# A change to a kernel

A Trainium2 kernel in raw Bass. Each change is traced through the code before it is run; then its result is given, and at the end why.

## The inputs

The reference program's inputs, by name, type and shape:

~~~text
x: float32 [64, 128, 160]
ctx_2048: float32 [64, 77, 256]
fside_S_0: float32 [128]
L0_xattn_a1_wq: float32 [160, 1280]
L0_xattn_a1_wk: float32 [160, 1280]
L0_xattn_a1_wv: float32 [160, 1280]
L0_xattn_a1_wo: float32 [1280, 160]
L0_xattn_a1_bo: float32 [160]
L0_xattn_a2_wq: float32 [160, 1280]
L0_xattn_a2_wk: float32 [256, 1280]
L0_xattn_a2_wv: float32 [256, 1280]
L0_xattn_a2_wo: float32 [1280, 160]
L0_xattn_a2_bo: float32 [160]
L0_xattn_ff_w1: float32 [160, 1280]
L0_xattn_ff_b1: float32 [1280]
L0_xattn_ff_w2: float32 [640, 160]
L0_xattn_ff_b2: float32 [160]
L0_xattn_ln1_g: float32 [160]
L0_xattn_ln1_b: float32 [160]
L0_xattn_ln2_g: float32 [160]
L0_xattn_ln2_b: float32 [160]
L0_xattn_ln3_g: float32 [160]
L0_xattn_ln3_b: float32 [160]
L1_xattn_W_q: float32 [160, 160]
L1_xattn_W_k: float32 [256, 160]
L1_xattn_W_v: float32 [256, 160]
L1_xattn_W_k_ip: float32 [256, 160]
L1_xattn_W_v_ip: float32 [256, 160]
L1_xattn_W_out: float32 [160, 160]
L1_xattn_b_out: float32 [160]
~~~

## The kernel

This version passes the check below. Parts that the changes do not touch are left out, as marked.

~~~python
import concourse.bass as bass
from concourse import mybir
from contextlib import ExitStack
def xattn_program(nc: bass.Bass, D, out: bass.AP):
    fp32 = mybir.dt.float32
    f32r = mybir.dt.float32r
    ALU = mybir.AluOpType
    ACT = mybir.ActivationFunctionType
    AX = mybir.AxisListType.X
    x_dram, ctx_dram = D["x"], D["ctx_2048"]
    B, N, C = x_dram.shape
    T, E = ctx_dram.shape[1:]
    H, DH = 20, 64
    INNER = H * DH
    FF = 4 * C
    GB = 4
    GROUPS = B // GB
    NP = H // 2
    HB = GB // 2
    HT = HB * 128
    U0 = NP * 2
    M = C - 128
    NIP = 4
    TT = T - NIP
    TS = T + NIP + 1
    D1 = C // H
    GS = TT + NIP + 1
    GV = GS + 2 * D1
    W1 = 5
    SCALE0, SCALE1 = DH ** -0.5, D1 ** -0.5
    SEM_SCALE, EPS_LN, EPS_L2 = 0.5, 1e-5, 1e-12
    K0 = [N, T]
    NL0 = 2 * U0
    F = FF // 128
    STEP = 60
    L1_SLOT = [4, 5, 7, 8, 10, 11, 13, 14, 16, 17, 22, 24, 27, 30, 33, 37, 42, 47, 50, 53]
    LAST_L1_SLOT = list(range(4, 14)) + list(range(20, 30))
    L0_SLOT = [s for s in range(STEP) if s not in L1_SLOT]
    NORM_SLOT = {(0, 0): -12, (0, 1): 2, (1, 0): 27, (1, 1): 40, (2, 0): 52, (2, 1): 65, (3, 0): 60, (3, 1): 71}
    FF_SLOT = [55, 55, 56, 56, 57] + [68, 68, 69, 69, 70]
    Q1_SLOT = [62, 73]
    PREP_SLOT = [23, 31]
# ... lines 43 to 50 stand in the diff
            return ctx.enter_context(nc.sbuf_tensor(name, shape, dt))
        def split_weights(name, n):
            return (sb(name + "_hi", [128, n], f32r), sb(name + "_lo", [128, n], f32r),
# ... lines 54 to 59 left out
        w_o = [sb("w_o0", [128, NP, C]), sb("w_o1", [128, NP, C])]
# ... lines 61 to 74 left out
        ident = sb("ident", [128, 128])
# ... lines 76 to 78 left out
        own_head = small[0:H * NIP, :].rearrange("p (h d) -> p h d", d=D1)
        p_half = sb("p_half", [128, H])
        p_mhalf = sb("p_mhalf", [128, GB])
        xres = sb("xres", [128, 3, HB, C])
        x1 = sb("x1", [128, GB, C])
        shared = sb("shared", [128, HB, E])
        cin, gl = shared[0:TS, :, :], shared[:, :, :]
# ... lines 86 to 92 stand in the diff
        mv = sb("mv", [128, HB, 2])
# ... lines 94 to 108 stand in the diff
        vip_sb = spare[0:GB * NIP, 320:320 + C]
        ipTs = spare[0:H * NIP, 480:608]
        q1T = sb("q1T", [128, 2, 2, HT])
        vbd_sb = sb("vbd_sb", [H * NIP, 2, H, D1])
        gv = sb("gv", [TT, 2, NP, GV])
        sip = sb("sip", [128, 2, H, NIP])
        qq = sb("qq", [128, 2, H])
        rr = sb("rr", [128, 2, H])
        r20 = sb("r20", [128, 4, H])
        o1 = sb("o1", [128, 2, H, D1])
        sem4 = sb("sem4", [128, 2, H, NIP])
# ... lines 120 to 130 stand in the diff
        stage_used = sem("stage_used")
        plain_in = sem("plain_in")
        hi_done = sem("hi_done")
# ... lines 134 to 139 left out
            SPLITS.append(([(D[name][128:C, :], M * r, M * r + M) for r in range(4)], tiles[2][:, :], None, n))
        for name, tile in (("L0_xattn_a2_wk", w_kc), ("L0_xattn_a2_wv", w_vc),
                           ("L1_xattn_W_k", w_k1), ("L1_xattn_W_v", w_v1)):
# ... lines 143 to 149 stand in the diff
        PLAIN.append((w_2[:, :, :], D["L0_xattn_ff_w2"].rearrange("(p k) n -> k p n", k=128)))
        for w, t in (("L1_xattn_W_k_ip", w_kip), ("L1_xattn_W_v_ip", w_vip)):
# ... lines 152 to 161 left out
        with nc.Block() as block:
            @block.sync
            def _(sp):
                count = [0, 0]
                for i, (parts, _, _, n) in enumerate(SPLITS):
                    if i >= 2:
                        sp.wait_ge(stage_used, i - 1)
                    for src, p0, p1 in parts:
                        sp.dma_start(stage[i % 2][p0:p1, 0:n], src).then_inc(stage_in[i % 2], 16)
            @block.scalar
            def _(act):
# ... lines 173 to 175 left out
                for i, (parts, hi, lo, n) in enumerate(SPLITS):
                    count[i % 2] += 16 * len(parts)
                    act.wait_ge(stage_in[i % 2], count[i % 2])
                    nc.scalar.activation(hi, stage[i % 2][:, 0:n], mybir.ActivationFunctionType.Copy)\
# ... lines 180 to 182 left out
            def _(dve):
                for i, (parts, hi, lo, n) in enumerate(SPLITS):
                    s = stage[i % 2]
                    dve.wait_ge(hi_done, i + 1)
                    if lo is not None:
                        nc.vector.tensor_tensor(lo, s[:, 0:n], hi.bitcast(fp32), ALU.subtract).then_inc(stage_used, 1)
                    else:
                        nc.vector.tensor_tensor(hi[M:2 * M], s[M:2 * M, 0:n], hi[M:2 * M].bitcast(fp32), ALU.subtract)
# ... lines 191 to 197 stand in the diff
            def _(pool):
                g = nc.gpsimd
# ... lines 200 to 207 left out
                done(g.memset(ident[:, :], 0.0))
                done(g.affine_select(out=ident[:, :], in_=ident[:, :], compare_op=ALU.not_equal, fill=1.0,
                                     base=0, pattern=[[-1, 128]], channel_multiplier=1))
                done(g.memset(is_ip[:, :], 1.0))
                done(g.affine_select(out=is_ip[:, :], in_=is_ip[:, :], compare_op=ALU.is_ge, fill=0.0,
                                     base=-T, pattern=[[0, 1]], channel_multiplier=1))
                done(g.tensor_scalar(not_ip[:, :], is_ip[:, :], -1.0, 1.0, ALU.mult, ALU.add))
                done(g.memset(own16, 1.0))
                done(g.affine_select(out=own16, in_=own16, compare_op=ALU.is_ge, fill=0.0,
                                     base=0, pattern=[[-D1, 16]], channel_multiplier=1))
                done(g.affine_select(out=own16, in_=own16, compare_op=ALU.is_ge, fill=0.0,
                                     base=D1 - 1, pattern=[[D1, 16]], channel_multiplier=-1))
                done(g.tensor_tensor(head_of_row[:, :], own16[:, 0:4], own16[:, 4:8], ALU.add))
                done(g.tensor_tensor(head_of_row[:, :], head_of_row[:, :], own16[:, 8:12], ALU.add))
                done(g.tensor_tensor(head_of_row[:, :], head_of_row[:, :], own16[:, 12:16], ALU.add))
                done(g.memset(own_head, 1.0))
                done(g.affine_select(out=own_head, in_=own_head, compare_op=ALU.is_ge, fill=0.0,
                                     base=0, pattern=[[-NIP, H], [0, D1]], channel_multiplier=1))
                done(g.affine_select(out=own_head, in_=own_head, compare_op=ALU.is_ge, fill=0.0,
                                     base=NIP - 1, pattern=[[NIP, H], [0, D1]], channel_multiplier=-1))
                pk = pick[:, :, :].rearrange("p b (h n) -> p b h n", n=NIP)
                done(g.memset(pick[:, :, :], 0.0))
                done(g.affine_select(out=pk, in_=pk, compare_op=ALU.not_equal, fill=1.0, base=0,
                                     pattern=[[-NIP, GB], [0, H], [-1, NIP]], channel_multiplier=1))
        names = ["x_in0", "x_in1", "x_in2", "c_in", "out_done0", "out_done1", "job_full",
# ... lines 233 to 239 stand in the diff
                 "qq_done", "n20_done", "d_chain", "tail_part", "sip_done", "sipe_done", "mask_done",
                 "ipT_done", "o1_done", "o1T_done", "y_done", "pool_own"]
        S = {n: sem(n) for n in names}
        def l1_slots(g):
            return L1_SLOT if g < GROUPS - 1 else LAST_L1_SLOT
        UNIT_AT = {}
        for g in range(GROUPS):
            for n, s in enumerate(L0_SLOT):
                UNIT_AT[STEP * g + s] = ("l0", g, n)
            for k, s in enumerate(l1_slots(g)):
                UNIT_AT[STEP * (g + 1) + s] = ("l1", g, k)
# ... lines 251 to 257 stand in the diff
        def slots(at):
            table = {}
# ... lines 260 to 262 left out
        NORMS = sorted((STEP * g + s, g, k, h) for g in range(GROUPS) for (k, h), s in NORM_SLOT.items())
# ... lines 264 to 266 left out
        preps_at = slots((STEP * g + PREP_SLOT[h], (g, h)) for g in range(GROUPS) for h in range(2))
        tails_at = slots((tail_slot(g, b) + d, (g, b, d)) for g in range(GROUPS) for b in range(GB) for d in range(-1, 9))
        def ctx1_slot(g, b):
            return STEP * g + (CTX1_SLOT if g < GROUPS - 1 else LAST_CTX1_SLOT)[b]
        def k1_slot(g, h, r):
            return STEP * g + (K1_SLOT if g < GROUPS - 1 else LAST_K1_SLOT)[h][r]
        late_at = slots(
            [(t + 1, ("v", u[1], u[2] // 2)) for t, u in UNIT_AT.items() if u[0] == "l0" and u[2] % 2 == 0]
            + [(t + (1 if k == 3 else 2), ("xT", g, k, h)) for t, g, k, h in NORMS]
            + [(STEP * g + Q1_SLOT[h], ("q1", g, h)) for g in range(GROUPS) for h in range(2)]
            + [(STEP * g + PREP_SLOT[h] + 1, ("cT", g, h)) for g in range(GROUPS) for h in range(2)]
            + [(tail_slot(g, b) + d, (kind, g, b)) for d, kind in ((5, "ipT"), (6, "ip"), (7, "oT1"), (8, "y"))
               for g in range(GROUPS) for b in range(GB)]
            + [(STEP * g + s + 1, ("down", g, i)) for g in range(GROUPS) for i, s in enumerate(FF_SLOT)]
            + [(STEP * g + s, ("ff", g, i)) for g in range(GROUPS) for i, s in enumerate(FF_SLOT)]
# ... lines 282 to 296 stand in the diff
        def bank(name):
            return PG[JOB[name] % len(PG)]
        def x_of(g, h):
            return xres[:, (2 * g + h) % 3, :, :]
        def block_of(g, n):
# ... lines 302 to 307 stand in the diff
                if g0 >= 0:
                    engine.wait_ge(S["pv_done"], PLACE[("l1", g0, W1 * b0 + W1 - 1)] + 1)
            @block.sync
            def _(sp):
                def load_context(g, h):
                    for rows, t0, t1 in ((slice(0, T), 0, T), (slice(T, T + NIP), TT, T)):
                        sp.dma_start(cin[rows, :, :], ctx_dram[GB * g + HB * h:GB * g + HB * h + HB, t0:t1, :]
                                     .rearrange("b t e -> t b e")).then_inc(S["c_in"], 16)
                def store(g, b):
                    sp.wait_ge(S["y_done"], GB * g + b + 1)
                    sp.dma_start(out[GB * g + b], x1[:, b, :]).then_inc(S[f"out_done{b // HB}"], 16)
                def load_x(g, h):
                    g0, h0 = divmod(2 * g + h - 3, 2)
                    if g0 >= 0:
                        sp.wait_ge(S["down_added"], NTH[("down", g0, F * h0)])
                    sp.dma_start(x_of(g, h), x_dram[GB * g + HB * h:GB * g + HB * h + HB].rearrange("b n c -> n b c"))\
# ... lines 324 to 326 left out
                for g in range(GROUPS + 1):
                    if g >= 2:
                        store(g - 2, 3)
                    if g < GROUPS:
                        if g >= 1:
                            sp.wait_ge(S["h_done"], NTH[("ff", g - 1, 2 * F - 1)])
# ... lines 333 to 337 left out
                    if g < GROUPS:
                        sp.wait_ge(S["job_full"], JOB[("cT", g, 0)] + 1)
# ... lines 340 to 349 left out
            def _(pe):
                mm = nc.tensor.matmul
                tr = nc.tensor.transpose
# ... lines 353 to 376 left out
                def wait_nT(g, k, h):
                    pe.wait_ge(S["nT_act"], NORM[(g, k, h)] + 1)
                    pe.wait_ge(S["nT_dve"], NORM[(g, k, h)] + 1)
                def job(name):
                    kind, g, i = name[0], name[1], name[-1]
                    if JOB[name] >= len(PG):
                        pe.wait_ge(*read_out(JOBS[JOB[name] - len(PG)]))
                    ps = bank(name)
                    if kind == "cT":
                        pe.wait_ge(S["c_dve"], HB * (2 * g + i + 1))
                        for c in range(2):
                            for b in range(HB):
                                last = tr(ps[:, TS * (HB * c + b):TS * (HB * c + b + 1)],
                                          cin[:, b, 128 * c:128 * c + 128], ident[0:TS, 0:TS])
                    elif kind == "xT":
                        pe.wait_ge(S["nx_done"], NORM[name[1:]] + 1)
                        for part in range(2):
                            for b in range(HB):
                                last = tr(ps[:, HT * part + 128 * b:HT * part + 128 * b + 128],
                                          nx[:, b, 128 * part:128 * part + 128], ident[:, :])
                    elif kind == "qk":
                        a, h, p = i // U0, i // NP % 2, i % NP
                        if p == 0:
                            wait_nT(g, a, h)
                            if a == 1:
                                pe.wait_ge(S["cT_act"], 2 * g + h + 1)
                                pe.wait_ge(S["cT_dve"], 2 * g + h + 1)
                        rows160(ps[:, 0:HT], w_q[a], 128 * p, h)
                        if a == 0:
# ... lines 406 to 415 stand in the diff
                            o = ps[0:K0[a], 256 * b:256 * b + 256]
                            if a == 0:
                                last = rows160_out(o, w_v0, 128 * p, 256, h, b)
                            else:
                                last = ctx_rows(o, w_vc, 128 * p, 256, HB * h + b, T)
                    elif kind == "ff":
# ... lines 422 to 424 left out
                        rows160(ps[:, 0:HT], w_1, FF + 128 * t, 2)
                        last = rows160(ps[:, HT:2 * HT], w_1, 128 * t, 2)
                    elif kind == "down":
                        pe.wait_ge(S["h_done"], NTH[("ff", g, i)])
                        for b in range(HB):
                            last = mm(ps[:, C * b:C * b + C], hT[:, NTH[name] % 2, 128 * b:128 * b + 128], w_2[:, i % F, :],
                                      start=True, stop=True)
                    elif kind == "q1":
# ... lines 433 to 453 left out
                    elif kind == "ipT":
                        pe.wait_ge(S["mask_done"], GB * g + i + 1)
                        last = tr(ps[0:H * NIP, 0:128], sip[:, i % 2, :, :].rearrange("p h n -> p (h n)"), ident[:, :])
                    elif kind == "ip":
                        pe.wait_ge(S["ipT_done"], GB * g + i + 1)
                        last = mm(ps[:, 0:C], ipTs[:, :], vbd_sb[:, i % 2, :, :].rearrange("p h d -> p (h d)"),
                                  start=True, stop=True)
                    elif kind == "oT1":
                        pe.wait_ge(S["o1_done"], GB * g + i + 1)
# ... lines 463 to 465 left out
                    elif kind == "y":
                        pe.wait_ge(S["o1T_done"], GB * g + i + 1)
                        mm(ps[:, 0:C], o1T[:, 0:128], w_out[:, :], start=True, stop=False)
                        last = mm(ps[:, 0:C], o1T[96:128, 128:256], small[96:128, :], start=False, stop=True)
                    last.then_inc(S["job_full"], 1)
                def wo(g, n):
                    m, p = NL0 * g + n, n % NP
                    pe.wait_ge(S["ots_done"], m + 1)
                    if p == 0 and m > 0:
                        pe.wait_ge(S["x_done"], block_of(g, n))
                    for b in range(HB):
                        last = mm(PW[:, C * b:C * b + C], OTs[:, n % 2, 128 * b:128 * b + 128], w_o[n // U0][:, p, :],
                                  start=(p == 0 and b == 0), stop=(p == NP - 1), skip_group_check=True)
                    last.then_inc(S["wo_done"], 1)
                def scores(u):
                    place, (layer, g, n) = PLACE[u], u
                    if place >= 2:
                        pe.wait_ge(S["sub_done"], place - 1)
                    ps = PS[place % 2]
                    if layer == "l0":
                        J, kstep = (N, 128) if n < U0 else (T, TS)
                        pe.wait_ge(S["qk_done"], NL0 * g + n + 1)
                        for b in range(HB):
                            last = mm(ps[:, 2 * J * b:2 * J * b + 2 * J], qk[:, n % 2, 0, 128 * b:128 * b + 128],
                                      qk[:, n % 2, 1:3, kstep * b:kstep * b + J], start=True, stop=True)
                    else:
                        b, w = n // W1, n % W1
# ... lines 493 to 497 left out
                        last = mm(ps[:, 0:4 * T], q1T[row:row + 32, h, r, 128 * (b % HB):128 * (b % HB) + 128],
                                  kbd[row:row + 32, r, b % HB, :, :].rearrange("p h t -> p (h t)"),
                                  start=True, stop=True)
# ... lines 501 to 526 stand in the diff
                            pe.wait_ge(S["gv_done"], NTH[("ctx1", g, b)])
                            pe.wait_ge(S["gram_done"], NTH[("ctx1", g, b)])
                        for i in range(4):
                            off = D1 * (i % 2)
                            last = mm(PV[:, GV * i + off:GV * i + off + GS + D1],
                                      PTs[0:TT, place % 2, 128 * i:128 * i + 128],
                                      gv[:, b % 2, 2 * w + i // 2, off:off + GS + D1], start=True, stop=True)
                    last.then_inc(S["pv_done"], 1)
# ... lines 535 to 550 stand in the diff
            def _(act):
                a_ = nc.scalar.activation
                def take(name):
                    act.wait_ge(S["job_full"], JOB[name] + 1)
                    return bank(name)
                def job(name):
                    kind, g, i = name[0], name[1], name[-1]
                    if kind == "cT":
                        w = HB * TS
                        a_(cT[:, :, 0, w * i:w * i + w], take(name)[:, 0:2 * w].rearrange("p (c n) -> p c n", c=2),
                           ACT.Copy).then_inc(S["cT_act"], 1)
                    elif kind == "xT":
                        a_(nT[:, nT_of(name[2], i), 0:2, :].rearrange("p r n -> p (r n)"), take(name)[:, :], ACT.Copy)\
                            .then_inc(S["nT_act"], 1)
                    elif kind == "qk":
                        ps, kw = take(name), HT if i < U0 else HB * TS
                        a_(qk[:, i % 2, 0, :], ps[:, 0:HT], ACT.Copy)
                        for e in range(2):
# ... lines 569 to 579 stand in the diff
                        if NTH[name] > 2:
                            act.wait_ge(S["h_done"], NTH[name] - 2)
                        a_(gl[:, NTH[name] % 2, :], ps[:, 0:HT], ACT.Gelu, bias=b_1[:, F + t:F + t + 1])\
                            .then_inc(S["gelu_done"], 1)
                    elif kind == "q1":
                        a_(q1T[:, i, :, :].rearrange("p r n -> p (r n)"), take(name)[:, :], ACT.Copy)\
                            .then_inc(S["q1_done"], 1)
                    elif kind == "ctx1":
                        ps = take(name)
                        wait_gv_used(act, g, i)
                        a_(gv[:, i % 2, :, D1:D1 + TT], ps[0:TT, 0:TT].unsqueeze(1).to_broadcast([TT, NP, TT]), ACT.Copy)
                        a_(gv[:, i % 2, :, D1 + TT:D1 + T],
                           ps[0:TT, T:T + NIP].unsqueeze(1).to_broadcast([TT, NP, NIP]), ACT.Copy)\
                            .then_inc(S["gram_done"], 1)
                    elif kind == "ipT":
# ... lines 595 to 600 stand in the diff
                    if place >= 2:
                        act.wait_ge(S["pv_done"], place - 1)
                    J = K0[n // U0] if layer == "l0" else TT
                    a_(PTs[0:J, place % 2, :], PT[0:J, :], ACT.Copy).then_inc(S["pts_done"], 1)
                def exp(u):
# ... lines 606 to 612 stand in the diff
                    if g + h:
                        act.wait_ge(S["c_dve"], HB * (2 * g + h))
                    for b in range(HB):
                        if g + h + b:
# ... lines 617 to 625 stand in the diff
                    for g, b, part in tails_at(t):
                        if part == 3:
                            act.wait_ge(S["sip_done"], GB * g + b + 1)
                            e = sip[:, b % 2, :, :]
                            a_(e, e, ACT.Exp).then_inc(S["sipe_done"], 1)
                    for g, h in preps_at(t):
                        context_squares(g, h)
                    for name in late_at(t):
                        job(name)
            @block.vector
            def _(dve):
# ... lines 637 to 642 left out
                def take(name):
                    dve.wait_ge(S["job_full"], JOB[name] + 1)
                    return bank(name)
# ... lines 646 to 690 left out
                def job(name):
                    kind, g, i = name[0], name[1], name[-1]
                    if kind == "cT":
                        ps = take(name)
# ... lines 695 to 697 left out
                        v.tensor_tensor(cT[:, :, 1, w * i:w * i + w], ps, cT[:, :, 0, w * i:w * i + w].bitcast(fp32),
                                        ALU.subtract)
                        for c in range(2):
                            last = v.tensor_copy(cipT[:, c, HB * NIP * i:HB * NIP * (i + 1)].rearrange("p (b n) -> p b n", n=NIP),
                                                 ps[:, c, :].rearrange("p (b t) -> p b t", t=TS)[:, :, TT:T])
                        last.then_inc(S["cT_dve"], 1)
                    elif kind == "xT":
                        ps, n = take(name), nT_of(name[2], i)
                        dve.wait_ge(S["nT_act"], NORM[name[1:]] + 1)
                        v.tensor_tensor(nT[:, n, 2, :], ps[:, 0:HT], nT[:, n, 0, :].bitcast(fp32), ALU.subtract)
                        v.tensor_tensor(nT[64:128, n, 1, :], ps[64:128, HT:2 * HT], nT[64:128, n, 1, :].bitcast(fp32),
# ... lines 709 to 715 stand in the diff
                        ps = take(name)
                        dve.wait_ge(S["gelu_done"], NTH[name])
                        v.scalar_tensor_tensor(hT[:, NTH[name] % 2, :], ps[:, HT:2 * HT], b_1[:, t:t + 1],
                                               gl[:, NTH[name] % 2, :], ALU.add, ALU.mult).then_inc(S["h_done"], 1)
                    elif kind == "down":
                        h, t = i // F, i % F
                        ps = take(name)
# ... lines 723 to 729 left out
                        v.tensor_tensor(x1[:, HB * h:HB * h + HB, :], ps[:, 0:HB * C].rearrange("p (b c) -> p b c", c=C),
                                        x, ALU.add).then_inc(S["down_added"], 1)
                    elif kind == "k1":
                        ps, r, kw = take(name), name[2], HB * TS
# ... lines 734 to 744 left out
                    elif kind == "vip":
                        v.tensor_copy(vip_sb[:, :], take(name)[0:GB * NIP, 0:C]).then_inc(S["vip_done"], 1)
                    elif kind == "ctx1":
# ... lines 748 to 750 left out
                        for h in range(2):
                            v.tensor_copy(gv[:, i % 2, :, (D1 + GS) * h:(D1 + GS) * h + D1],
                                          ps[0:TT, TS:TS + C].rearrange("p (q h d) -> p q h d", h=2, d=D1)[:, :, h, :])
                        v.tensor_tensor(vbd_sb[:, i % 2, :, :],
                                        ps[0:H * NIP, TS + C:TS + 2 * C].rearrange("p (h d) -> p h d", d=D1),
                                        own_head, ALU.mult).then_inc(S["gv_done"], 1)
                    elif kind == "ip":
                        o = o1[:, i % 2, :, :].rearrange("p h d -> p (h d)")
                        v.tensor_tensor(o, take(name)[:, 0:C], o, ALU.add).then_inc(S["o1_done"], 1)
                    elif kind == "y":
                        if i % HB == 0:
                            dve.wait_ge(S["bias_added"], NORM[(g, 3, i // HB)] + 1)
                        v.tensor_tensor(x1[:, i, :], take(name)[:, 0:C], x1[:, i, :], ALU.add).then_inc(S["y_done"], 1)
                def block_out(g, n):
                    dve.wait_ge(S["wo_done"], NL0 * g + n + 1)
                    dve.wait_ge(S["bias_added"], NORM[(g, n // U0, n // NP % 2)] + 1)
                    x = x_of(g, n // NP % 2)
                    v.tensor_tensor(x, PW[:, 0:HB * C].rearrange("p (b c) -> p b c", c=C), x, ALU.add)\
                        .then_inc(S["x_done"], 1)
                def softmax_in(u):
# ... lines 771 to 808 stand in the diff
                        v.tensor_tensor(o1[:, b % 2, 4 * w + h:4 * w + 3 + h:2, :], pv,
# ... lines 810 to 818 stand in the diff
                    if part == 0:
                        dve.wait_ge(S["n20_done"], j + 1)
                        then(v.tensor_tensor(r20[:, 1, :], r20[:, 0, :], rr[:, k, :], ALU.mult))
                        then(v.tensor_scalar(r20[:, 2, :], r20[:, 1, :], EPS_L2, None, ALU.max))
                        v.reciprocal(r20[:, 3, :], r20[:, 2, :]).then_inc(S["tail_part"], 1)
                    elif part == 1:
                        dve.wait_ge(S["tail_part"], 4 * j + 1)
                        then(v.scalar_tensor_tensor(sem4[:, k, :, :], sem4[:, k, :, :], SEM_SCALE,
                                                    r20[:, 3, :].unsqueeze(2).to_broadcast([128, H, NIP]), ALU.mult, ALU.mult))
                        v.scalar_tensor_tensor(e, e, SCALE1, sem4[:, k, :, :], ALU.mult, ALU.add)\
                            .then_inc(S["tail_part"], 1)
                    else:
                        dve.wait_ge(S["tail_part"], 4 * j + 2)
                        v.tensor_reduce(r20[:, 1, :], e, AX, ALU.max).then_inc(S["tail_part"], 1)
                        dve.wait_ge(S["tail_part"], 4 * j + 3)
                        v.tensor_tensor(e, e, r20[:, 1, :].unsqueeze(2).to_broadcast([128, H, NIP]), ALU.subtract)\
                            .then_inc(S["sip_done"], 1)
                def image_probs(g, b, part):
                    e, j = sip[:, b % 2, :, :], GB * g + b
                    if part == 3:
                        dve.wait_ge(S["sipe_done"], j + 1)
                        then(v.tensor_reduce(r20[:, 2, :], e, AX, ALU.add))
                        v.reciprocal(r20[:, 3, :], r20[:, 2, :]).then_inc(S["tail_part"], 1)
                    else:
                        dve.wait_ge(S["tail_part"], 4 * j + 4)
                        then(v.tensor_scalar(r20[:, 2, :], r20[:, 3, :], fside[:, 0:1], None, ALU.mult))
# ... lines 845 to 856 stand in the diff
                        job(name)
                    for g, k, h in norms_at(t):
# ... lines 859 to 866 left out
                    for g, b, part in tails_at(t):
                        if 0 <= part < 3:
                            image_scores(g, b, part)
                        elif 3 <= part < 5:
                            image_probs(g, b, part)
            @block.gpsimd
            def _(pool):
                gp = nc.gpsimd
# ... lines 875 to 879 left out
                def rstd_of(g, k, h):
                    pool.wait_ge(S["ln_stats"], REAL_NORM[(g, k, h)] + 1)
                    then(gp.tensor_scalar(vp[:, :].unsqueeze(2), mv[:, :, 1:2], EPS_LN, None, ALU.add))
                    gp.tensor_tensor(rstd[:, :], vp[:, :], p_mhalf[:, 0:HB], ALU.pow).then_inc(S["rstd_done"], 1)
                def add_bias(g, k, h):
# ... lines 885 to 887 left out
                    else:
                        x = x1[:, HB * h:HB * h + HB, :]
# ... lines 890 to 896 stand in the diff
                            add_bias(g, k, h)
                    for g, k, h in norms_at(t):
                        if k == 3:
                            add_bias(g, k, h)
                    for g, h in preps_at(t):
                        pool.wait_ge(S["c_sq"], HB * (2 * g + h + 1))
                        gp.tensor_tensor(cst[:, 1, :], cst[:, 0, :], p_half[0:TS, 0:HB], ALU.pow).then_inc(S["c_pow"], 1)
                    for g, b, part in tails_at(t):
                        if part == -1:
                            pool.wait_ge(S["qq_done"], W1 * (GB * g + b + 1))
                            gp.tensor_tensor(r20[:, 0, :], qq[:, b % 2, :], p_half[:, :], ALU.pow).then_inc(S["n20_done"], 1)
# ... lines 908 to 929 left out
~~~

## The check

Each version is built for the chip and then run in the instruction-level simulator with its race detector on. The run must end, and the outputs must be finite and agree with the reference within bounds. A version can fail by a data race, a semaphore race, a deadlock, NaN or inf, wrong values, a read of memory that it has not written, or a refusal by the build. The simulator fills memory that was never written with NaN and refuses most reads of bytes that still belong to an earlier tile.

## Change 1, to the kernel above

~~~diff
--- before.py
+++ after.py
@@ -43,8 +43,8 @@
     VIP_SLOT = 53
     K1_SLOT = {0: (54, 57), 1: (77, 78)}
     LAST_K1_SLOT = {0: (54, 57), 1: (74, 75)}
-    CTX1_SLOT = {0: 58, 1: 65, 2: 81, 3: 88}
-    LAST_CTX1_SLOT = {0: 58, 1: 65, 2: 79, 3: 84}
+    CTX1_SLOT = {0: 58, 1: 65, 2: 82, 3: 89}
+    LAST_CTX1_SLOT = {0: 58, 1: 65, 2: 80, 3: 85}
     ctx = ExitStack()
     with ctx:
         def sb(name, shape, dt=fp32):
@@ -86,7 +86,6 @@
         cT = sb("cT", [128, 2, 2, GB * TS], f32r)
         cipT = sb("cipT", [128, 2, GB * NIP])
         cst = sb("cst", [TS, 4, HB])
-        lt = sb("lt", [128, HB, C])
         nx = sb("nx", [128, HB, 256])
         nT = sb("nT", [128, 3, 3, HT], f32r)
         st6 = sb("st6", [128, HB, 6])
@@ -94,15 +93,15 @@
         rstd = sb("rstd", [128, HB])
         vp = sb("vp", [128, HB])
         qk = sb("qk", [128, 2, 3, HT])
-        v_sb = sb("v_sb", [128, 2, HB, 4, DH + 1])
-        SE = sb("SE", [128, 3, 512])
+        v_sb = sb("v_sb", [128, 2, HB, 4, DH])
+        SE = sb("SE", [128, 4, 512])
         PTs = sb("PTs", [128, 2, 512])
-        work = sb("work", [128, 1024])
-        ON = work[:, 0:512].rearrange("p (i n) -> p i n", i=2)
-        OTs = work[:, 512:1024].rearrange("p (i n) -> p i n", i=2)
+        OTs = sb("OTs", [128, 2, HT])
         mx = sb("mx", [128, 2, 4])
+        sums = sb("sums", [128, 2, 4])
         rs = sb("rs", [128, 2, 4])
         hT = sb("hT", [128, 2, HT])
+        lt = hT[:, :, :].rearrange("p a b -> p (a b)")[:, 0:HB * C].rearrange("p (b c) -> p b c", c=C)
         kbd = sb("kbd", [128, 2, HB, 4, T])
         spare = kbd[:, 1, :, :, :].rearrange("p b h t -> p (b h t)")
         pick = spare[0:GB * NIP, 0:GB * H * NIP].rearrange("p (b m) -> p b m", b=GB)
@@ -120,11 +119,11 @@
         o1T = sb("o1T", [128, 256])
         own16 = r20[:, 0, 0:16]
         csq = nx[0:TS, 0, :]
-        PG = [ctx.enter_context(nc.psum_tensor(f"PG{i}", [128, 512], fp32)) for i in range(2)]
+        PG = [ctx.enter_context(nc.psum_tensor(f"PG{i}", [128, 512], fp32)) for i in range(3)]
         PW = ctx.enter_context(nc.psum_tensor("PW", [128, 512], fp32))
         PS = [ctx.enter_context(nc.psum_tensor(f"PS{i}", [128, 512], fp32)) for i in range(2)]
         PT = ctx.enter_context(nc.psum_tensor("PT", [128, 512], fp32))
-        PVS = [ctx.enter_context(nc.psum_tensor(f"PV{i}", [128, 512], fp32)) for i in range(2)]
+        PVS = [ctx.enter_context(nc.psum_tensor(f"PV{i}", [128, 512], fp32)) for i in range(1)]
         def sem(name):
             return ctx.enter_context(nc.semaphore(name))
         stage_in = [sem("stage_in0"), sem("stage_in1")]
@@ -143,7 +142,7 @@
             n = D[name].shape[1]
             for c in range(2):
                 SPLITS.append(([(D[name][128 * c:128 * c + 128, :], 0, 128)], tile[:, c, 0, :], tile[:, c, 1, :], n))
-        stage = [SE[:, :, :].rearrange("p a b -> p (a b)"), qk[:, :, :, :].rearrange("p a i b -> p (a i b)")]
+        stage = [SE[:, 0:3, :].rearrange("p a b -> p (a b)"), qk[:, :, :, :].rearrange("p a i b -> p (a i b)")]
         PLAIN = []
         for a, w in enumerate(("L0_xattn_a1_wo", "L0_xattn_a2_wo")):
             PLAIN.append((w_o[a][:, :, :], D[w].rearrange("(p k) n -> k p n", k=128)))
@@ -191,7 +190,6 @@
                         nc.vector.tensor_tensor(hi[3 * M:4 * M], s[3 * M:4 * M, 0:n], hi[3 * M:4 * M].bitcast(fp32),
                                                 ALU.subtract).then_inc(stage_used, 1)
                 dve.wait_ge(stage_used, len(SPLITS))
-                nc.vector.memset(v_sb[:, :, :, :, :], 1.0)
                 nc.vector.memset(gv[:, :, :, :], 1.0)
                 nc.vector.memset(qk[:, :, :, :], 0.0)
             @block.gpsimd
@@ -233,7 +231,7 @@
                  "ln_stats", "ln_t", "rstd_done", "nx_done", "nT_act", "nT_dve", "bias_added",
                  "c_sq", "c_pow", "c_dve", "cT_act", "cT_dve",
                  "qk_done", "v_done",
-                 "s_done", "mx_done", "sub_done", "exp_done", "pt_done", "pts_done", "pv_done", "rs_done",
+                 "s_done", "mx_done", "sub_done", "exp_done", "sum_done", "p_done", "pt_done", "pts_done", "pv_done", "rs_done", "rr_done",
                  "on_done", "ots_done", "wo_done", "x_done",
                  "gelu_done", "h_done", "down_added",
                  "q1_done", "kbd_done", "vip_done", "gram_done", "gv_done",
@@ -251,7 +249,7 @@
         PLACE = {UNIT_AT[t]: i for i, t in enumerate(sorted(UNIT_AT))}
         FIRST, LAST = -STEP // 4, STEP * GROUPS + STEP
         def tail_slot(g, b):
-            return STEP * (g + 1) + l1_slots(g)[W1 * b + W1 - 1] + 5
+            return STEP * (g + 1) + l1_slots(g)[W1 * b + W1 - 1] + 6
         def l0_at(t):
             u = UNIT_AT.get(t)
             return u if u is not None and u[0] == "l0" else None
@@ -282,15 +280,15 @@
             + [(k1_slot(g, h, r), ("k1", g, r, h)) for g in range(GROUPS) for h in range(2) for r in range(2)]
             + [(STEP * g + VIP_SLOT, ("vip", g, 0)) for g in range(GROUPS)]
             + [(ctx1_slot(g, b), ("ctx1", g, b)) for g in range(GROUPS) for b in range(GB)])
-        def mid_jobs(t):
-            return [(kind,) + l0_at(t + d)[1:] for kind, d in (("qk", 2), ("ot", -4)) if l0_at(t + d) is not None]
-        JOBS = [j for t in range(FIRST, LAST) for j in mid_jobs(t) + late_at(t)]
+        def qk_at(t):
+            return [("qk",) + l0_at(t + 2)[1:]] if l0_at(t + 2) is not None else []
+        JOBS = [j for t in range(FIRST, LAST) for j in qk_at(t) + late_at(t)]
         JOB = {name: n for n, name in enumerate(JOBS)}
         NTH, seen = {}, {}
         for name in JOBS:
             NTH[name] = seen[name[0]] = seen.get(name[0], 0) + 1
         def read_out(name):
-            freed_by = {"xT": "nT_dve", "qk": "qk_done", "ot": "ots_done", "v": "v_done", "cT": "cT_dve", "ff": "h_done",
+            freed_by = {"xT": "nT_dve", "qk": "qk_done", "v": "v_done", "cT": "cT_dve", "ff": "h_done",
                         "down": "down_added", "q1": "q1_done", "k1": "kbd_done", "vip": "vip_done",
                         "ctx1": "gv_done", "ipT": "ipT_done", "ip": "o1_done", "oT1": "o1T_done", "y": "y_done"}
             return S[freed_by[name[0]]], NTH[name]
@@ -302,6 +300,12 @@
             return 4 * g + n // NP
         def nT_of(k, h):
             return h if k < 2 else 2
+        UNITS = [UNIT_AT[t] for t in sorted(UNIT_AT)]
+        def l1_count(g, k):
+            return GB * W1 * g + k + 1
+        def pv_read(place):
+            layer, g, n = UNITS[place]
+            return (S["ots_done"], NL0 * g + n + 1) if layer == "l0" else (S["on_done"], l1_count(g, n))
         with nc.Block() as block:
             def wait_gv_used(engine, g, b):
                 g0, b0 = divmod(GB * g + b - 2, GB)
@@ -406,10 +410,6 @@
                             last = rows160(ps[:, HT:2 * HT], w_k0, 128 * p, h)
                         else:
                             last = ctx_cols(ps[:, HT:HT + HB * TS], w_kc, 128 * p, h)
-                    elif kind == "ot":
-                        pe.wait_ge(S["on_done"], PLACE[("l0", g, i)] + 1)
-                        for b in range(HB):
-                            last = tr(ps[:, 128 * b:128 * b + 128], ON[:, i % 2, 128 * b:128 * b + 128], ident[:, :])
                     elif kind == "v":
                         a, h, p = 2 * i // U0, 2 * i // NP % 2, 2 * i % NP
                         for b in range(HB):
@@ -501,26 +501,30 @@
                     last.then_inc(S["s_done"], 1)
                 def probs_transposed(u):
                     place, (layer, g, n) = PLACE[u], u
-                    pe.wait_ge(S["exp_done"], place + 1)
+                    if layer == "l0":
+                        pe.wait_ge(S["p_done"], NL0 * g + n + 1)
+                    else:
+                        pe.wait_ge(S["exp_done"], place + 1)
                     if place >= 1:
                         pe.wait_ge(S["pts_done"], place)
                     J = K0[n // U0] if layer == "l0" else TT
                     for i in range(4):
-                        last = tr(PT[0:J, 128 * i:128 * i + 128], SE[:, place % 3, J * i:J * i + J], ident[:, :])
+                        last = tr(PT[0:J, 128 * i:128 * i + 128], SE[:, place % 4, J * i:J * i + J], ident[:, :])
                     last.then_inc(S["pt_done"], 1)
                 def probs_v(u):
                     place, (layer, g, n) = PLACE[u], u
                     pe.wait_ge(S["pts_done"], place + 1)
-                    PV = PVS[place % 2]
-                    if place >= 2:
-                        pe.wait_ge(S["on_done"], place - 1)
+                    PV = PVS[place % len(PVS)]
+                    if place >= len(PVS):
+                        pe.wait_ge(*pv_read(place - len(PVS)))
                     if layer == "l0":
                         pe.wait_ge(S["v_done"], (NL0 * g + n) // 2 + 1)
                         J = K0[n // U0]
                         for i in range(4):
-                            last = mm(PV[:, (DH + 1) * i:(DH + 1) * (i + 1)],
-                                      PTs[0:J, place % 2, 128 * i:128 * i + 128],
-                                      v_sb[0:J, n // 2 % 2, i // 2, 2 * (n % 2) + i % 2, :], start=True, stop=True)
+                            b, e = divmod(i, 2)
+                            last = mm(PV[DH * e:DH * e + DH, 128 * b:128 * b + 128],
+                                      v_sb[0:J, n // 2 % 2, b, 2 * (n % 2) + e, :],
+                                      PTs[0:J, place % 2, 128 * i:128 * i + 128], start=True, stop=True)
                     else:
                         b, w = n // W1, n % W1
                         if w == 0:
@@ -535,16 +539,14 @@
                 for t in range(FIRST, LAST):
                     if t + 1 in UNIT_AT:
                         scores(UNIT_AT[t + 1])
-                    if t - 1 in UNIT_AT:
-                        probs_transposed(UNIT_AT[t - 1])
-                    if l0_at(t + 2) is not None:
-                        job(("qk",) + l0_at(t + 2)[1:])
-                    if l0_at(t - 5) is not None:
-                        wo(*l0_at(t - 5)[1:])
+                    if t - 2 in UNIT_AT:
+                        probs_transposed(UNIT_AT[t - 2])
+                    for name in qk_at(t):
+                        job(name)
                     if l0_at(t - 4) is not None:
-                        job(("ot",) + l0_at(t - 4)[1:])
-                    if t - 2 in UNIT_AT:
-                        probs_v(UNIT_AT[t - 2])
+                        wo(*l0_at(t - 4)[1:])
+                    if t - 3 in UNIT_AT:
+                        probs_v(UNIT_AT[t - 3])
                     for name in late_at(t):
                         job(name)
             @block.scalar
@@ -569,11 +571,6 @@
                             last = a_(qk[DH * e:DH * e + DH, i % 2, 1 + e, 0:kw], ps[DH * e:DH * e + DH, HT:HT + kw],
                                       ACT.Copy)
                         last.then_inc(S["qk_done"], 1)
-                    elif kind == "ot":
-                        ps, m = take(name), NL0 * g + i
-                        if m >= 2:
-                            act.wait_ge(S["wo_done"], m - 1)
-                        a_(OTs[:, i % 2, :], ps[:, 0:HT], ACT.Copy).then_inc(S["ots_done"], 1)
                     elif kind == "ff":
                         h, t = i // F, i % F
                         ps = take(name)
@@ -595,6 +592,13 @@
                         a_(ipTs[:, :], take(name)[0:H * NIP, 0:128], ACT.Copy).then_inc(S["ipT_done"], 1)
                     elif kind == "oT1":
                         a_(o1T[:, :], take(name)[:, 0:256], ACT.Copy).then_inc(S["o1T_done"], 1)
+                def ot_out(u):
+                    place, (layer, g, n) = PLACE[u], u
+                    m = NL0 * g + n
+                    act.wait_ge(S["pv_done"], place + 1)
+                    if m >= 2:
+                        act.wait_ge(S["wo_done"], m - 1)
+                    a_(OTs[:, n % 2, :], PVS[place % len(PVS)][:, 0:HT], ACT.Copy).then_inc(S["ots_done"], 1)
                 def pt_out(u):
                     place, (layer, g, n) = PLACE[u], u
                     act.wait_ge(S["pt_done"], place + 1)
@@ -606,7 +610,7 @@
                     place, (layer, g, n) = PLACE[u], u
                     act.wait_ge(S["sub_done"], place + 1)
                     J, scale = (K0[n // U0], SCALE0) if layer == "l0" else (TT, SCALE1)
-                    e = SE[:, place % 3, 0:4 * J]
+                    e = SE[:, place % 4, 0:4 * J]
                     a_(e, e, ACT.Exp, scale=scale).then_inc(S["exp_done"], 1)
                 def context_squares(g, h):
                     act.wait_ge(S["c_in"], 32 * (2 * g + h + 1))
@@ -617,9 +621,11 @@
                             act.wait_ge(S["c_sq"], HB * (2 * g + h) + b)
                         a_(csq, cin[:, b, :], ACT.Square, accum_out=cst[:, 0, b:b + 1]).then_inc(S["c_sq"], 1)
                 for t in range(FIRST, LAST):
-                    if t - 1 in UNIT_AT:
-                        pt_out(UNIT_AT[t - 1])
-                    for name in mid_jobs(t):
+                    if l0_at(t - 4) is not None:
+                        ot_out(UNIT_AT[t - 4])
+                    if t - 2 in UNIT_AT:
+                        pt_out(UNIT_AT[t - 2])
+                    for name in qk_at(t):
                         job(name)
                     if t in UNIT_AT:
                         exp(UNIT_AT[t])
@@ -709,7 +715,7 @@
                                         ALU.subtract).then_inc(S["nT_dve"], 1)
                     elif kind == "v":
                         ps, J = take(name), K0[2 * i // U0]
-                        v.tensor_copy(v_sb[0:J, i % 2, :, :, 0:DH],
+                        v.tensor_copy(v_sb[0:J, i % 2, :, :, :],
                                       ps[0:J, :].rearrange("p (b h d) -> p b h d", b=HB, h=4)).then_inc(S["v_done"], 1)
                     elif kind == "ff":
                         h, t = i // F, i % F
@@ -771,38 +777,37 @@
                     place, (layer, g, n) = PLACE[u], u
                     dve.wait_ge(S["s_done"], place + 1)
                     J, step = (K0[n // U0],) * 2 if layer == "l0" else (TT, T)
-                    e = SE[:, place % 3, 0:4 * J]
+                    e = SE[:, place % 4, 0:4 * J]
                     sc = PS[place % 2][:, 0:4 * step].rearrange("p (i j) -> p i j", j=step)
                     v.tensor_reduce(mx[:, place % 2, :], sc[:, :, 0:J], AX, ALU.max).then_inc(S["mx_done"], 1)
                     dve.wait_ge(S["mx_done"], place + 1)
-                    if place >= 3:
-                        dve.wait_ge(S["pt_done"], place - 2)
+                    if place >= 4:
+                        dve.wait_ge(S["pt_done"], place - 3)
                     last = v.tensor_tensor(e.rearrange("p (i j) -> p i j", j=J), sc[:, :, 0:J],
                                            mx[:, place % 2, :].unsqueeze(2).to_broadcast([128, 4, J]), ALU.subtract)
                     if layer == "l1":
                         b, w = n // W1, n % W1
                         last = v.tensor_copy(sip[:, b % 2, 4 * w:4 * w + 4, :], sc[:, :, TT:T])
                     last.then_inc(S["sub_done"], 1)
+                def prob_sums(u):
+                    place, (layer, g, n) = PLACE[u], u
+                    m, J = NL0 * g + n, K0[n // U0]
+                    dve.wait_ge(S["exp_done"], place + 1)
+                    v.tensor_reduce(sums[:, n % 2, :], SE[:, place % 4, 0:4 * J].rearrange("p (i j) -> p i j", j=J), AX, ALU.add)\
+                        .then_inc(S["sum_done"], 1)
+                    dve.wait_ge(S["sum_done"], m + 1)
+                    if m >= 2:
+                        dve.wait_ge(S["p_done"], m - 1)
+                    v.reciprocal(rs[:, n % 2, :], sums[:, n % 2, :]).then_inc(S["rs_done"], 1)
                 def unit_out(u):
                     place, (layer, g, n) = PLACE[u], u
-                    PV = PVS[place % 2]
+                    PV, j = PVS[place % len(PVS)], l1_count(g, n)
                     dve.wait_ge(S["pv_done"], place + 1)
-                    if layer == "l0":
-                        m = NL0 * g + n
-                        o = PV[:, 0:4 * (DH + 1)].rearrange("p (i d) -> p i d", d=DH + 1)
-                        v.reciprocal(rs[:, n % 2, :].unsqueeze(2), o[:, :, DH:DH + 1]).then_inc(S["rs_done"], 1)
-                        dve.wait_ge(S["rs_done"], place + 1)
-                        if m >= 2:
-                            dve.wait_ge(S["job_full"], JOB[("ot",) + divmod(m - 2, NL0)] + 1)
-                        v.tensor_tensor(ON[:, n % 2, :].rearrange("p (i d) -> p i d", d=DH), o[:, :, 0:DH],
-                                        rs[:, n % 2, :].unsqueeze(2).to_broadcast([128, 4, DH]), ALU.mult)\
-                            .then_inc(S["on_done"], 1)
-                        return
                     b, w = n // W1, n % W1
                     o = PV[:, 0:4 * GV].rearrange("p (i d) -> p i d", d=GV)
                     r = rr[:, b % 2, 4 * w:4 * w + 4]
-                    v.reciprocal(r.unsqueeze(2), o[:, :, D1 + T:D1 + T + 1]).then_inc(S["rs_done"], 1)
-                    dve.wait_ge(S["rs_done"], place + 1)
+                    v.reciprocal(r.unsqueeze(2), o[:, :, D1 + T:D1 + T + 1]).then_inc(S["rr_done"], 1)
+                    dve.wait_ge(S["rr_done"], j)
                     for h in range(2):
                         pv = PV[:, 0:4 * GV].rearrange("p (q d) -> p q d", d=2 * GV)\
                             [:, :, (2 * GV - D1) * h:(2 * GV - D1) * h + D1]
@@ -810,9 +815,9 @@
                                         r[:, h:3 + h:2].unsqueeze(2).to_broadcast([128, 2, D1]), ALU.mult)
                     v.tensor_tensor(sem4[:, b % 2, 4 * w:4 * w + 4, :], o[:, :, D1 + TT:D1 + T],
                                     r.unsqueeze(2).to_broadcast([128, 4, NIP]), ALU.mult)
-                    gp = SE[:, place % 3, 0:4 * TT].rearrange("p (i j) -> p i j", j=TT)
+                    gp = SE[:, place % 4, 0:4 * TT].rearrange("p (i j) -> p i j", j=TT)
                     v.tensor_tensor(gp, o[:, :, D1:D1 + TT], gp, ALU.mult).then_inc(S["on_done"], 1)
-                    dve.wait_ge(S["on_done"], place + 1)
+                    dve.wait_ge(S["on_done"], j)
                     v.tensor_reduce(qq[:, b % 2, 4 * w:4 * w + 4], gp, AX, ALU.add).then_inc(S["qq_done"], 1)
                 def image_scores(g, b, part):
                     k, e, j = b % 2, sip[:, b % 2, :, :], GB * g + b
@@ -845,12 +850,14 @@
                         v.tensor_tensor(e, e, r20[:, 2, :].unsqueeze(2).to_broadcast([128, H, NIP]), ALU.mult)\
                             .then_inc(S["mask_done"], 1)
                 for t in range(FIRST, LAST):
-                    if t - 3 in UNIT_AT:
-                        unit_out(UNIT_AT[t - 3])
+                    if t - 4 in UNIT_AT and l0_at(t - 4) is None:
+                        unit_out(UNIT_AT[t - 4])
                     if t in UNIT_AT:
                         softmax_in(UNIT_AT[t])
-                    if l0_at(t - 5) is not None and l0_at(t - 5)[2] % NP == NP - 1:
-                        block_out(*l0_at(t - 5)[1:])
+                    if l0_at(t - 1) is not None:
+                        prob_sums(UNIT_AT[t - 1])
+                    if l0_at(t - 4) is not None and l0_at(t - 4)[2] % NP == NP - 1:
+                        block_out(*l0_at(t - 4)[1:])
                     for g, h in preps_at(t):
                         context_scale(g, h)
                     for name in late_at(t):
@@ -890,7 +897,16 @@
                         pool.wait_ge(S["nx_done"], NORM[(g, k, h)] + 1)
                     gp.tensor_tensor(x, x, bias[:, k, :].unsqueeze(1).to_broadcast([128, HB, C]), ALU.add)\
                         .then_inc(S["bias_added"], 1)
+                def normalise(u):
+                    place, (layer, g, n) = PLACE[u], u
+                    J = K0[n // U0]
+                    pool.wait_ge(S["rs_done"], NL0 * g + n + 1)
+                    e = SE[:, place % 4, 0:4 * J].rearrange("p (i j) -> p i j", j=J)
+                    gp.tensor_tensor(e, e, rs[:, n % 2, :].unsqueeze(2).to_broadcast([128, 4, J]), ALU.mult)\
+                        .then_inc(S["p_done"], 1)
                 for t in range(FIRST, LAST):
+                    if l0_at(t - 1) is not None:
+                        normalise(UNIT_AT[t - 1])
                     for g, k, h in norms_at(t - 1):
                         if k < 3:
                             rstd_of(g, k, h)
~~~

### Trace

1. The hunks in diff order.
   - CTX1_SLOT and LAST_CTX1_SLOT move two entries by one slot.
   - `lt` becomes a view of `hT`.
   - `v_sb` loses its ones column; SE goes from 3 to 4 slots; `work`/`ON` go; `OTs` stands alone; `sums` is new.
   - PG has 3 banks and PV 1.
   - `stage` uses `SE[:, 0:3, :]`, and the v_sb memset is removed.
   - Semaphores sum_done, p_done and rr_done are new.
   - `tail_slot` is +6 instead of +5.
   - The "ot" jobs are removed and `pv_read` is added.
   - PE transposes unit t-2, runs wo on t-4 and probs_v on t-3. probs_v writes the transposed output directly.
   - ACT gains `ot_out`. DVE runs unit_out (l1 only) at t-4 and gains `prob_sums`. Pool gains `normalise`.

2. PSUM and shapes. Banks: PG 3, PW 1, PS 2, PT 1, PV 1, total 8, the number per partition. `hi[M:2 * M]` with r in range(4) gives M=32, so C=160 and D1=8. `lt` needs HB*C=320 of hT's 512 columns, so it fits. SBUF: SE adds 2048 bytes, while ON frees 2048 and lt 1280, so the total shrinks.

3. New matmul form. `PV[DH * e:DH * e + DH, 128 * b:...]` starts at partition 0 or 64, both legal column tiles. Lhs is v_sb[0:J, 64] and rhs is PTs[0:J, 128], so the output is 64 x 128. The four writes all use start=True, which clears bits over the bank and the written quadrants but leaves data (the Trainium skill's PSUM page). None of the four accumulates, so all the data stands. Row 64e+d, column 128b+q is the layout the removed transpose of ON produced. v_sb rows 0:J are written by the v job before they are read, so the removed memset leaves no unwritten byte in the read range.

4. PV with one bank. probs_v of place p waits `pv_read(p-1)`: ots_done (ACT read) for l0, on_done with l1_count for l1. on_done is incremented by the last PV-reading instruction on DVE. ACT and DVE each wait pv_done first. Order holds.

5. SE ring. For l0, place p is written by softmax_in in DVE loop s, exponentiated by ACT in s, summed in s+1, scaled by Pool in s+1, and transposed by PE in s+2 after p_done. Place p+4 waits `pt_done >= place - 3`, which is transposition of p. For l1 the in-place gp product runs in unit_out in loop s+4, ahead of softmax_in in the same DVE loop, p+4 has a slot of at least s+4, and DVE's own on_done and mx_done waits stand between the gp product and its reduce and the write of p+4. Ordered.

6. sums and rs. The reduce increments sum_done; the reciprocal waits m+1, closing the same-engine read-after-write that the VectorE page warns of. rs[n%2] is rewritten only after `p_done >= m - 1`, so Pool has finished m-2. Pool's rs_done wait carries exp_done with it. The Pool operands are all SBUF. That handoff is sound.

7. Deadlock question. At loop t PE needs p_done of unit t-2, made in Pool loop t-1 from DVE loop t-1. ACT ot_out(t-4) needs pv_done from PE loop t-1. PE wo(t-4) needs that ot_out, at the head of ACT loop t. probs_v(t-3) needs pts_done from ACT loop t-1. Pool normalise(t-1) needs DVE prob_sums in loop t, ahead of context_scale there. The printed waits form no cycle; the DVE line applying the norm is left out, and xT at t+2 agrees with an apply in t+1.

8. lt inside hT. LN norms (k<3) sit at slots 48, 2, 27, 40, 52 and 5 modulo 60. ff and down occupy 55 to 58 and 8 to 11. The windows do not meet, and DVE's down job has waited job_full, so PE has read hT before a later norm. The lt lines are left out; nothing printed contradicts this.

9. v_sb reuse. Units 2i-4 and 2i-3 read the half that v(i) overwrites. probs_v of 2i-3 is now in PE loop s(2i-3)+3, at or before s(2i)+1, and precedes late jobs inside a loop. DVE's job_full wait covers it, as matmuls complete in order.

10. Tail shift: vbd_sb and gv. In normal groups L1_SLOT[4] is 10, so tail_slot of b=0 is 16 relative to the next step, and "ip" (reads vbd_sb[0]) is at 22. ctx1 of b=2 moved to 82, relative 22. In the late list as written, ip precedes ctx1, so job_full of ctx1 covers that read.

11. Tail shift: sip. Its half b%2 is read by PE in the ipT job: `tr(ps[0:H * NIP, 0:128], sip[:, i % 2, :, :]...)`, at tail_slot+5. It is next written by DVE in softmax_in: `v.tensor_copy(sip[:, b % 2, 4 * w:4 * w + 4, :], sc[:, :, TT:T])`, for b+2. What makes that write wait for that read? The function is printed whole. Its waits are s_done >= place+1, mx_done, and pt_done >= place-3.
   Last group, relative slots: LAST_L1_SLOT[4]=8, so the tail of b=0 is 14 and ipT is in PE loop 19, among late jobs. The first unit of b=2 is index 10, slot 20. Its scores are issued at the head of PE loop 19, by `if t + 1 in UNIT_AT: scores(...)`. So PE order in loop 19 is scores(20), then ipT(b=0). s_done for slot 20 rises before ipT has read sip[0].
   Before the change the tail was 13 and ipT was in loop 18, ahead of scores(20), so s_done covered the read.

12. Can another DVE wait cover it? pt_done at place-3 names the unit four places back, slot 10, transposed in PE loop 12. No unit stands at slot 16, so unit_out does not run in DVE loop 20. DVE loop 19 has no late job it reads: ctx1(b=2) is at 20, k1 at 14 and 15, ff/down end at 11, and no l0 units remain for v. Tail part 0 of b=1, at 19, waits n20_done, which Pool raises. ipT itself is read by ACT, and DVE waits for ipT_done nowhere printed. mask_done orders DVE part 4 (loop 18) before PE's read, not the read before the rewrite. Nothing closes this.

13. Other trips. Last group, b=1: index 9 is slot 13, tail 19, ipT loop 24. b=3 starts at index 15, slot 25, scores at the head of PE loop 24: the same gap on sip[1]. Normal group, b=0: slot 10, tail 16, ipT loop 21; b=2 starts at slot 22, scores heading loop 21. There v(n=10) is a late job at 21, listed ahead of ipT; the body of slots() is partly left out, so that case leans on the list order. The two last-group cases do not. Normal b=1: tail 23, ipT 28, b=3 starts at 37, amply ordered.

14. o1, for comparison: oT1 of b=0 is at loop 21 in the last group, and the first unit_out of b=2 is at 24, whose pv_done comes from PE loop 23. That one is ordered.

15. Weighing. The arithmetic, banks, SE ring and new semaphores hold together. The fault is the moved tail: PE's ipT read of sip and DVE's sip write two images later are no longer joined by any wait. The race detector can report that whatever the timing, and even if the actual times keep values right. The forecast is a data race on `sip`, met before any wrong value; the remaining doubt is the left-out lines.

Verdict before the run: it fails with a data race (chance of passing: 10 in 100).

### Result

The version failed with a data race.

~~~text
RaceCondition: Single-core race (core 0)
WRITE(sip) without proper synchronization with prior op READ(sip) which is PE instruction #1624, but this WRITE is only synchronized with PE instructions through #1623.
Prior Instruction I-2816 :  PE Matmult wait:S[mask_done]>=1 out=[dt.float32@PG0_set:[[512, 80], [1, 128]]] in=[dt.float32@ident_set:[[128, 128], [1, 128]], dt.float32@sip_set:[[160, 128], [1, 80]]] start_tensor_calc=True stop_tensor_calc=True is_transpose=True tile_size=(128, 128) tile_position=(0, 0)  update:S[job_full]++1
Current Instruction I-46105 : DVE TensorCopy out=[dt.float32@sip_set:[[160, 128], [1, 16]]] in=[dt.float32@PS0_set+73:[[512, 128], [77, 4], [1, 4]]]  update:S[sub_done]++1
~~~

## Trying a fix

Steps 11 to 13 found this: PE #1624 is `ipT` of g=0, b=0 (`mask_done>=1`), and I-46105 is b=2's first `sip` copy, synchronized only through #1623. The copy must wait for that job; a `job_full` wait before it mends every group.

~~~diff
--- before.py
+++ after.py
@@ -788,4 +788,7 @@
                     if layer == "l1":
                         b, w = n // W1, n % W1
+                        j = GB * g + b - 2
+                        if w == 0 and j >= 0:
+                            dve.wait_ge(S["job_full"], JOB[("ipT",) + divmod(j, GB)] + 1)
                         last = v.tensor_copy(sip[:, b % 2, 4 * w:4 * w + 4, :], sc[:, :, TT:T])
                     last.then_inc(S["sub_done"], 1)
~~~

The first unit of each image waits for `ipT` two images back; later units follow in DVE order. In the last group `ipT` stands in PE loops 19 and 24, the waits in DVE loops 20 and 25, and `mask_done` comes from loops 18 and 23, so no cycle appears. All `job_full` increments come from PE, in order. No memory is added. Left-out lines, `lt` inside `hT` and the shorter slots of the last group may hide a second fault. Chance of passing: 83 in 100.

The patched version passed the check.

The run confirms the cause and the patch for this check; the patched version was not run on a chip. It cures the fault, since the first `sip` copy of an image now follows the PE read of the same half. The forecast's "The first unit of each image waits" is too wide: `j >= 0` leaves out the first two images. Given up is some overlap: that copy, and the DVE work behind it, cannot run ahead of `ipT`.

## Why change 1 failed

The rule is that a buffer may be rewritten only by an instruction ordered after its last read; across engines that order comes from a wait, or a chain of waits, that covers the read. A count raised by an earlier instruction of the reading engine does not cover it. Before the change, PE issued ipT at least a loop ahead of the next scores for that half, so `s_done` covered it by issue order alone. The Trainium skill's architecture overview calls unsynchronised access to shared memory a real hazard, so a chip could transpose overwritten scores; how often is not known.

The trace in hindsight. The verdict was right. Step 11 decided it: scores before ipT on PE, and no DVE wait on ipT. Step 12 ruled out the other DVE waits as cover, and step 13 extended the count to the other trips; the deciding counts in these steps hold.

The normal-group case in step 13, which leaned on list order, fits the message if GROUPS exceeds one. Steps 7 and 8 rested partly on left-out lines for the norm and `lt`; the patched version, with those lines unchanged, settles them for the check.

To carry over. When a software-pipelined stage is moved by a slot, recheck every reused buffer that it reads or writes: find the order by which the next conflicting access follows the moved one, and where a wait gives it, compare the issue order of the counted instruction and the moved one.
